# A change to a kernel

A Trainium2 kernel in raw Bass. Each change is traced through the code before it is run; then its result is given, and at the end why.

## The inputs

From the reference program:

~~~python
kernel_name = 'mk_cond_seq_d2_seqx_r8_a44a9b'
~~~

The reference program's inputs, by name, type and shape:

~~~text
x: float32 [16, 128, 128]
cond_1024: float32 [16, 128]
mask_BxS_bk1: bool [16, 128]
L0_cond_norm1_w: float32 [128]
L0_cond_film1_w: float32 [128, 256]
L0_cond_film1_b: float32 [256]
L0_cond_q_w: float32 [128, 128]
L0_cond_q_b: float32 [128]
L0_cond_k_w: float32 [128, 128]
L0_cond_k_b: float32 [128]
L0_cond_v_w: float32 [128, 128]
L0_cond_v_b: float32 [128]
L0_cond_proj_w: float32 [128, 128]
L0_cond_proj_b: float32 [128]
L0_cond_norm2_w: float32 [128]
L0_cond_film2_w: float32 [128, 256]
L0_cond_film2_b: float32 [256]
L0_cond_mlp_w1: float32 [128, 512]
L0_cond_mlp_b1: float32 [512]
L0_cond_mlp_w2: float32 [512, 128]
L0_cond_mlp_b2: float32 [128]
L1_cond_qkv_w: float32 [384, 128]
L1_cond_qkv_b: float32 [384]
L1_cond_proj_w: float32 [128, 128]
L1_cond_proj_b: float32 [128]
L1_cond_fc1_w: float32 [512, 128]
L1_cond_fc1_b: float32 [512]
L1_cond_fc2_w: float32 [128, 512]
L1_cond_fc2_b: float32 [128]
L1_cond_ada_w: float32 [768, 128]
L1_cond_ada_b: float32 [768]
~~~

## The kernel

This version passes the check below. Parts that the changes do not touch are left out, as marked.

~~~python
from contextlib import ExitStack
import concourse.bass as bass
from concourse import mybir
F32 = mybir.dt.float32
F32R = mybir.dt.float32r
BF16 = mybir.dt.bfloat16
I32 = mybir.dt.int32
ALU = mybir.AluOpType
ACT = mybir.ActivationFunctionType
AX = mybir.AxisListType
B, N, C = 16, 128, 128
H, HD = 16, 8
F = 4 * C
FC = F // C
G = 4
EPS = 1e-6
MASKED = -1e9
MASK_ROW, MAX_ROW = 1, 2
TILE, STEP = 32, 4
LEAD = 7
S_BANK = (0, 1, 0, 4)
T_BANK = (2, 5, 2, 3)
UP_BANK = (5, 2, 3, 0, 1) + (4, 2, 3, 0, 1) * 3
DOWN_BANK = (5, 7)
_W = [("cond", B), ("film1", 2 * C), ("film2", 2 * C), ("cols0", 16), ("qt", C), ("kt", C), ("vt", C),
      ("proj", C), ("x_end", 0), ("mlp1", F), ("mlp2", F), ("m_end", 0), ("ada", 6 * C),
      ("cols1", 16), ("q1", C), ("k1", C), ("v1", C), ("proj1", C), ("fc1", F), ("fc2", F)]
W_AT, _n = {}, 0
for _name, _size in _W:
    W_AT[_name] = _n
    _n += _size
W_ALL = _n
_R = [("proj_b", C), ("mlp_b2", C), ("proj1_b", C), ("fc2_b", C), ("gate_b", 2 * C)]
# ... lines 34 to 37 left out
R_ALL = _n
def build(nc, x, weights, rows, mask, gates, out):
    with ExitStack() as ctx:
        def sb(name, shape, dt=F32):
            return ctx.enter_context(nc.sbuf_tensor(name, shape, dt))
        def sem(name):
            return ctx.enter_context(nc.semaphore(name))
        W = sb("W", [128, W_ALL])
        R = sb("R", [128, R_ALL])
        xs = sb("xs", [N, B, C])
# ... lines 48 to 61 left out
        hT = [sb(f"hT{u}", [C, G, N]) for u in range(2)]
        scale = sb("scale", [C, 4, B])
        shift = sb("shift", [C, 4, B])
# ... lines 65 to 67 left out
        v0 = [flat[:, 1024 + 520 * u:1024 + 520 * u + 516].rearrange("p (g c) -> p g c", g=G) for u in range(2)]
        folded = flat[:, 2064:2064 + 2 * C + 3]
        wvp, key_row, key_mat, query_key, query_bias = (folded[:, a:b] for a, b in (
            (0, C + 1), (C, C + 1), (C + 1, 2 * C + 1), (2 * C + 1, 2 * C + 2), (2 * C + 2, 2 * C + 3)))
# ... lines 72 to 77 left out
        bias_a = sb("bias_a", [N, C])
# ... lines 79 to 94 left out
        aug_rows = nc.dram_tensor("aug_rows", (3, B, N), F32, kind="Internal").ap()
# ... lines 96 to 101 left out
        vx = [sb(f"vx{u}", [N, G, 8 * 64]) for u in range(2)]
# ... lines 103 to 109 left out
        attn = [sb(f"attn{u}", [N, C]) for u in range(2)]
        gated = [sb(f"gated{u}", [N, C]) for u in range(2)]
        ps = ctx.enter_context(nc.psum_tensor("ps", [128, 8, 512], F32))
        def bank(i):
            return ps[:, i, :].rearrange("p (g n) -> p g n", g=G)
        def w(name, size=C, at=0):
            a = W_AT[name] + at
            return W[:, a:a + size]
        def row(name, size=C, at=0):
            a = R_AT[name] + at
            return R[:, a:a + size]
        def col(name, j):
            return w(name, 1, j)
        COL = {"q_b": 0, "k_b": 1, "v_b": 2, "n1": 3, "n2": 4, "film1": 5, "film2": 7, "mlp_b1": 9}
        COL1 = {"ada": 0, "v_b": 6, "fc1": 7, "q_b": 11, "k_b": 12}
        names = """x_in0 x_in1 x_in2 x_in3 w_film w_attn0 w_ada w_mlp0 w_block1 rows_in mask_in mask_rin gate_out gate_in y_out
            ident_ok half_ok spare_ok stats_ok fold_mm fold_ok qcol_ok a_xa a_true a_first a_TA a_sq0 a_ms0 a_sq a_ms a_xd a_hd film_mm film_one film_ok silu_e silu_one silu_ok
            ada_mm ada_ok gate_ok  wvp_mm wvp_ok bias_ok bcol_ok pbias_ok zero_ok pad_zero aug_ok aug_out aug_in maskb_ok c_vinit
            a_pow a_xn a_xb a_T a_h a_Q a_K a_V a_qT a_kT a_v a_S a_max a_exp a_PT a_pT a_PV a_rden a_res
            b_pow b_xn b_xb b_T b_h b_M1 b_gelu b_M2 b_res
            c_pow c_xb c_gp c_xc c_Tx c_h c_Q c_K c_V c_q c_k c_v c_qs c_ks c_vh
# ... lines 131 to 133 left out
        PER_GROUP = 2 * G + 2
        def stats_end(k, g):
            n = G * k + g
            return PER_GROUP * (n - 1)
        K_BANK = (7, 6, 6, 6)
        V_BANK = (4, 6, 6, 6)
        block = ctx.enter_context(nc.Block())
        @block.sync
        def _(sp):
            for g in range(2):
                sp.dma_start(xs[:, G * g:G * g + G], x[:, G * g:G * g + G]).then_inc(s[f"x_in{g}"], 16)
            sp.dma_start(R[:, :], rows.partition_broadcast(128)).then_inc(s["rows_in"], 16)
            for g in range(2, 4):
                sp.dma_start(xs[:, G * g:G * g + G], x[:, G * g:G * g + G]).then_inc(s[f"x_in{g}"], 16)
            for n, (a, b) in enumerate((("ada", "q1"), ("mlp1", "m_end"), ("q1", None))):
                a, b = W_AT[a], W_AT[b] if b else W_ALL
                sp.dma_start(W[:, a:b], weights[:, a:b]).then_inc(s[("w_ada", "w_mlp0", "w_block1")[n]], 16)
            sp.dma_start(mask_i, mask.rearrange("b n -> (b n)").partition_broadcast(128)).then_inc(s["mask_in"], 16)
            zeros = gate[:, B // 2:B].rearrange("n b g c -> n (b g c)")
            sp.wait_ge(s["zero_ok"], 1)
            for to in (q_pad, k_pad):
                sp.dma_start(to[:].rearrange("p t b n -> p t (b n)"), zeros.unsqueeze(1).broadcast_to((128, 4, B * N)))\
                    .then_inc(s["pad_zero"], 16)
            for to in vx:
                sp.dma_start(to[:].rearrange("n b z -> n (b z)"), zeros).then_inc(s["pad_zero"], 16)
            sp.wait_ge(s["pad_zero"], 64)
            sp.wait_ge(s["aug_ok"], 3)
            sp.dma_start(aug_rows.rearrange("k b n -> b k n"), aug[:]).then_inc(s["aug_out"], 16)
            sp.wait_ge(s["aug_out"], 16)
            for k, (to, at) in enumerate(((q_pad, MASK_ROW), (k_pad, MASK_ROW), (k_pad, MAX_ROW))):
                sp.dma_start(to[at:128:TILE].rearrange("r t b n -> r t (b n)"),
                             aug_rows[k].rearrange("b n -> (b n)").partition_broadcast(4).unsqueeze(1)
                             .broadcast_to((4, 4, B * N))).then_inc(s["aug_in"], 16)
            sp.wait_ge(s["gate_ok"], 1)
            sp.dma_start(gates, gate_rows[:].rearrange("b g c -> b (g c)")).then_inc(s["gate_out"], 16)
            sp.wait_ge(s["gate_out"], 16)
            sp.wait_ge(s["maskb_ok"], 1)
            sp.dma_start(gate[:], gates.rearrange("b f -> (b f)").partition_broadcast(128)).then_inc(s["gate_in"], 16)
            def spread(to, of, g, signal):
                sp.dma_start(to[0:128:STEP, :, G * g:G * g + G], of[:]).then_inc(s[signal], 16)
            def spread_q(g):
                sp.wait_ge(s["c_q"], g + 1)
                spread(q_pad, q_sb, g, "c_qs")
            def spread_k(g):
                sp.wait_ge(s["c_k"], g + 1)
                spread(k_pad, k_sb, g, "c_ks")
            def shift(b):
                sp.wait_ge(s["c_nm"], b + 1)
                sp.dma_start(q_pad[MAX_ROW:128:TILE, :, b], nmT[b % 2][:]).then_inc(s["c_nms" + "01"[b % 2]], 16)
            spread_q(0)
            spread_k(0)
            for b in range(B):
                if b and b % G == 0 and b // G + 1 < B // G:
                    spread_q(b // G + 1)
                if b % G == 1 and b // G + 1 < B // G:
                    spread_k(b // G + 1)
                shift(b)
                if b == 0:
                    spread_q(1)
            for n, (b, size) in enumerate(((0, G), (G, G), (2 * G, G), (3 * G, 2), (B - 2, 1), (B - 1, 1))):
                sp.wait_ge(s["d_res"], n + 1)
                sp.dma_start(out[:, b:b + size], xs[:, b:b + size]).then_inc(s["y_out"], 16)
            sp.wait_ge(s["y_out"], 6 * 16)
        @block.tensor
        def _(pe):
            mm = nc.tensor.matmul
            def transposes(dst, src, signal):
                for j in range(G):
                    ins = nc.tensor.transpose(dst[:, j], src[:, j], ident[:])
                ins.then_inc(signal, 1)
            def warm(n):
                for _ in range(n):
                    mm(ps[:, 3, 0:N], ident[:], ident[:], start=True, stop=True, skip_group_check=True)
            def a_first_norm():
                for j in range(G):
                    pe.wait_ge(s[("a_xn", "a_xd")[j % 2]], j // 2 + 1)
                    ins = nc.tensor.transpose(bank(0 if j < 2 else 4)[:, j], xn[0][:, j], ident[:])
                    if j % 2:
                        ins.then_inc(s[("a_TA", "a_T")[j // 2]], 1)
            def a_first_query():
                pe.wait_ge(s["fold_ok"], 1)
                for half in range(2):
                    pe.wait_ge(s[("a_hd", "a_h")[half]], 1)
                    ins = mm(ps[:, 1, 2 * N * half:2 * N * half + 2 * N], key_mat, hT[0][:, 2 * half:2 * half + 2],
                             start=True, stop=True, skip_group_check=True)
                ins.then_inc(s["a_Q"], 1)
            def a_norm(g):
                pe.wait_ge(s["a_xn"], g + 2)
                transposes(bank(0), xn[g % 2], s["a_T"])
            def a_query(g):
                pe.wait_ge(s["a_h"], g + 1)
                pe.wait_ge(s["a_qT"], g)
                mm(ps[:, 1, :], key_mat, hT[g % 2][:], start=True, stop=True).then_inc(s["a_Q"], 1)
            def a_value(g):
                pe.wait_ge(s["wvp_ok"], 1)
                if g:
                    pe.wait_ge(s["a_v"], g)
                for j in range(G):
                    to = ps[:, 3, 129 * j:129 * j + 129] if j < 3 else ps[:, 2, 0:129]
                    ins = mm(to, hT[g % 2][:, j], wvp, start=True, stop=True, skip_group_check=True)
                ins.then_inc(s["a_V"], 1)
            def a_scores(g):
                u = g % 2
                pe.wait_ge(s["a_qT"], g + 1)
                for j in range(G):
                    ins = mm(bank(4 + 3 * u)[:, j], qT[u][:, j], hT[u][:, j], start=True, stop=True, skip_group_check=True)
                ins.then_inc(s["a_S"], 1)
                pe.wait_ge(s["a_v"], g + 1)
            def a_turn(g):
                pe.wait_ge(s["a_exp"], G * (g + 1))
                transposes(bank(5), p0[g % 2], s["a_PT"])
            def a_weighted(g):
                pe.wait_ge(s["a_pT"], g + 1)
                if g:
                    pe.wait_ge(s["a_res"], G * g)
                for j in range(G):
                    ins = mm(bank(6)[:, j], pT0[g % 2][:, j], v0[g % 2][:, j, 0:C], start=True, stop=True, skip_group_check=True)
                ins.then_inc(s["a_PV"], 1)
            def m_norm(p, g, t_bank):
                pe.wait_ge(s[p + "xn"], g + 1)
                if g:
                    pe.wait_ge(s[p + "h"], g)
                transposes(bank(t_bank), xn[g % 2], s[p + "T"])
            def b_up(g, fs=range(FC)):
                for f in fs:
                    if f == 0:
                        pe.wait_ge(s["b_h"], g + 1)
                    if g:
                        pe.wait_ge(s["b_gelu"], FC * (g - 1) + f + 1)
                    mm(ps[:, f, :], w("mlp1", C, C * f), hT[g % 2][:], start=True, stop=True).then_inc(s["b_M1"], 1)
            def b_down(g, js=range(G)):
                pe.wait_ge(s["b_gelu"], FC * (g + 1))
                if g:
                    pe.wait_ge(s["b_res"], g)
                for j in js:
                    for f in range(FC):
                        ins = mm(bank(5)[:, j], hid[g % 2][:, f, j], w("mlp2", C, C * f),
                                 start=(f == 0), stop=(f == FC - 1), skip_group_check=True)
                    if j == G - 1:
                        ins.then_inc(s["b_M2"], 1)
# ... lines 274 to 292 left out
            def d_last(j, o_bank):
                pe.wait_ge(s["d_w2"], j - 1)
                for f in range(FC):
                    ins = mm(bank(o_bank)[:, j], hid[1][:, f, j], hc[j % 2][:, f], start=(f == 0), stop=(f == FC - 1),
                             skip_group_check=True)
                ins.then_inc(s["d_M2"], 1)
            def turn_x(b):
                pe.wait_ge(s["c_xc"], b + 1)
                if b < LEAD + 1:
                    dst = ps[:, 6, N * (b % G):N * (b % G) + N]
                else:
                    dst = ps[:, 7, 2 * N:3 * N]
                nc.tensor.transpose(dst, xc[b % 4][:], ident[:]).then_inc(s["c_Tx"], 1)
            def project_q(g):
                pe.wait_ge(s["c_h"], G * (g + 1))
                mm(ps[:, 6, :], w("q1"), hc[g % 2][:], start=True, stop=True).then_inc(s["c_Q"], 1)
            def project_k(g):
                mm(ps[:, K_BANK[g], :], w("k1"), hc[g % 2][:], start=True, stop=True).then_inc(s["c_K"], 1)
            def project_v(g):
                for j in range(G):
                    ins = mm(bank(V_BANK[g])[:, j], hc[g % 2][:, j], w("v1"), start=True, stop=True,
                             skip_group_check=True)
                ins.then_inc(s["c_V"], 1)
            def second_value(half):
                if half:
                    pe.wait_ge(s["c_vh"], 1)
                for j in (2 * half, 2 * half + 1):
                    mm(ps[:, 7, N * (j % 2):N * (j % 2) + N], hc[1][:, j], w("v1"), start=True, stop=True,
                       skip_group_check=True)
            def heads(held, moved, b, r, t, to):
                some = slice(TILE * r, TILE * r + TILE)
                return mm(bank(to)[:, t], held[some, t, b], moved[some, t, b], start=True, stop=True, skip_group_check=True)
            def score(b, r, t, to):
                return heads(q_pad, k_pad, b, r, t, to)
            def score_t(b, r, t, to):
                return heads(k_pad, q_pad, b, r, t, to)
            def whole_scores(b):
                for t in range(4):
                    for r in range(4):
                        ins = score(b, r, t, r)
                        if t == 3 and r % 2:
                            ins.then_inc(s["c_S"], 1)
            def whole_scores_t(b):
                for t in range(4):
                    for r in range(4):
                        ins = score_t(b, r, t, r)
                        if t == 3 and r > 1:
                            ins.then_inc(s["c_T"], 1)
# ... lines 341 to 349 left out
            def shifted(b):
                pe.wait_ge(s["c_nms" + "01"[b % 2]], 16 * (b // 2 + 1))
# ... lines 352 to 360 left out
            def second_slot(b):
                if b == 2:
                    pe.wait_ge(s["c_v"], 1)
                    pe.wait_ge(s["b_res"], 4)
                pe.wait_ge(s["c_max"], 4 * b + 1)
                pe.wait_ge(s["c_exp"], 4 * (b - 2) + 1)
                slot(b, 1)
            def turn_maxima(b):
                pe.wait_ge(s["c_max"], 4 * b + 4)
                nc.tensor.transpose(ps[0:16, 6 if b else 7, 3 * N:4 * N], nm[b % 2][:], ident[:]).then_inc(s["c_NT"], 1)
# ... lines 371 to 379 left out
            def back_a(b):
                pe.wait_ge(s["c_oT"], 2 * b + 2)
                if b:
                    pe.wait_ge(s["c_on"], b)
                for e in range(2):
                    ins = nc.tensor.transpose(ps[:, 6, 128 * e:128 * e + 128], oT[b % 2][:, e], ident[:])
                ins.then_inc(s["c_T2"], 1)
            def back_b(b):
                pe.wait_ge(s["c_on"], b + 1)
                if b > 1:
                    pe.wait_ge(s["c_at"], b - 1)
                nc.tensor.transpose(ps[:, 7, N:2 * N], on[b % 2][:].rearrange("n h d -> n (h d)"), ident[:]).then_inc(s["c_T3"], 1)
            def back_c(b):
                pe.wait_ge(s["c_onT"], b + 1)
                mm(ps[:, 7, 0:C], onT[b % 2][:], w("proj1"), start=True, stop=True).then_inc(s["c_pr"], 1)
# ... lines 395 to 432 left out
            warm(10)
            pe.wait_ge(s["w_film"], 16)
            for j in range(4):
                ins = mm(ps[:, 7, B * j:B * j + B], w(("film1", "film2")[j // 2], C, C * (j % 2)), w("cond", B),
                         start=(j == 0), stop=True, skip_group_check=True)
            ins.then_inc(s["film_mm"], 1)
            warm(6)
            pe.wait_ge(s["w_attn0"], 16)
            pe.wait_ge(s["qcol_ok"], 1)
            at = 2 * N
# ... lines 443 to 447 left out
            a_first_norm()
            mm(ps[:, 5, 0:C], w("vt"), w("proj"), start=True, stop=True, skip_group_check=True).then_inc(s["wvp_mm"], 1)
            pe.wait_ge(s["bcol_ok"], 1)
            pe.wait_ge(s["fold_ok"], 1)
            mm(ps[:, 6, 0:C], bcol[:], w("proj"), start=True, stop=True, skip_group_check=True).then_inc(s["wvp_mm"], 1)
            a_first_query()
            pe.wait_ge(s["a_xa"], 1)
            a_norm(1)
            a_value(0)
            a_scores(0)
            for g in range(3):
                a_query(g + 1)
                a_value(g + 1)
                if g < 2:
                    a_norm(g + 2)
                if g == 0:
                    pe.wait_ge(s["bias_ok"], 1)
                a_turn(g)
                if g == 2:
                    m_norm("b_", 0, 4)
                a_scores(g + 1)
                a_weighted(g)
            pe.wait_ge(s["w_mlp0"], 16)
            b_up(0)
            a_turn(3)
# ... lines 473 to 482 left out
            pe.wait_ge(s["w_block1"], 16)
            pe.wait_ge(s["bcol_ok"], 2)
            mm(ps[:, 7, 3 * C:4 * C], bcol1[:], w("proj1"), start=False, stop=True, skip_group_check=True)\
                .then_inc(s["ada_mm"], 1)
# ... lines 487 to 585 left out
        def _(act):
            a = nc.scalar.activation
            act.dma_start(W[:, 0:W_AT["qt"]], weights[:, 0:W_AT["qt"]]).then_inc(s["w_film"], 16)
            act.dma_start(W[:, W_AT["qt"]:W_AT["x_end"]], weights[:, W_AT["qt"]:W_AT["x_end"]]).then_inc(s["w_attn0"], 16)
            act.dma_start(mask_ri[:], mask).then_inc(s["mask_rin"], 16)
            act.wait_ge(s["x_in0"], 16)
            for j in range(2, G):
                a(gtmp[:, j], xs[:, j], ACT.Square, accum_out=first_sum[:, j - 2:j - 1]).then_inc(s["a_sq0"], 1)
            act.wait_ge(s["w_film"], 16)
            a(cond_e[:], w("cond", B), ACT.Exp, scale=-1.0).then_inc(s["silu_e"], 1)
            def affine(p, g, k, src, js=range(G)):
                act.wait_ge(s[p + "T"], g + 1)
                for j in js:
                    b = G * g + j
                    ins = a(hT[g % 2][:, j], src[:, j], ACT.Identity, bias=shift[:, k, b:b + 1],
                            scale=scale[:, k, b:b + 1])
                ins.then_inc(s[p + "h"], 1)
            def a_q(g):
                act.wait_ge(s["a_Q"], g + 1)
                a(qT[g % 2], bank(1), ACT.Identity, bias=query_key).then_inc(s["a_qT"], 1)
            def a_v(g):
                act.wait_ge(s["a_V"], g + 1)
                a(v0[g % 2][:, 0:3], ps[:, 3, 0:387].rearrange("n (b c) -> n b c", b=3), ACT.Copy)
                a(v0[g % 2][:, 3], ps[:, 2, 0:129], ACT.Copy).then_inc(s["a_v"], 1)
            def a_exp(g):
                u = g % 2
                act.wait_ge(s["a_true"], 2 * g + 2)
                for j in range(G):
                    a(p0[u][:, j], bank(4 + 3 * u)[:, j], ACT.Exp, bias=emax[:, u, j:j + 1],
                      accum_out=aden[:, u, j:j + 1]).then_inc(s["a_exp"], 1)
            act.wait_ge(s["x_in1"], 16)
            act.wait_ge(s["a_sq0"], 2)
            for j in range(G):
                a(gtmp[:, j], xs[:, G + j], ACT.Square, accum_out=square_sum[:, j:j + 1]).then_inc(s["a_sq"], 1)
            act.wait_ge(s["fold_mm"], 1)
            a(folded[:, C:2 * C + 3], ps[:, 6, 2 * N:3 * N + 3], ACT.Copy, scale=C ** -0.5).then_inc(s["fold_ok"], 1)
            act.wait_ge(s["film_ok"], 1)
            affine("a_", 0, 0, bank(4), range(2, G))
            act.wait_ge(s["wvp_mm"], 1)
            a(wvp[:, 0:C], ps[:, 5, 0:C], ACT.Copy).then_inc(s["wvp_ok"], 1)
            act.wait_ge(s["a_pow"], 2)
            for j in range(2, G):
                ins = a(xn[1][:, j], xs[:, G + j], ACT.Copy, scale=rstd[:, 0, G + j:G + j + 1])
            ins.then_inc(s["a_xa"], 1)
            a_q(0)
            affine("a_", 1, 0, bank(0))
            a_v(0)
            a_exp(0)
            for g in range(1, 4):
                a_q(g)
                a_v(g)
                if g < 3:
                    affine("a_", g + 1, 0, bank(0))
                else:
                    affine("b_", 0, 1, bank(4))
                a_exp(g)
            def b_gelus(g, fs=range(FC)):
                for f in fs:
                    act.wait_ge(s["b_M1"], FC * g + f + 1)
                    if g > 1:
                        act.wait_ge(s["b_M2"], g - 1)
                    a(hid[g % 2][:, f], bank(f), ACT.Gelu, bias=col("cols0", COL["mlp_b1"] + f)).then_inc(s["b_gelu"], 1)
            b_gelus(0)
            affine("b_", 1, 1, bank(4))
# ... lines 650 to 654 left out
            def front_h(b):
                act.wait_ge(s["c_Tx"], {0: G, G: LEAD + 1}.get(b, b + 1))
                act.wait_ge(s["ada_ok"], 1)
                src = ps[:, 6, N * (b % G):N * (b % G) + N] if b < LEAD + 1 else ps[:, 7, 2 * N:3 * N]
                a(hc[b // G % 2][:, b % G], src, ACT.Identity, bias=shift[:, 2, b:b + 1],
                  scale=scale[:, 2, b:b + 1]).then_inc(s["c_h"], 1)
            def front_k(g):
                act.wait_ge(s["c_K"], g + 1)
                if g:
                    act.wait_ge(s["c_ks"], 16 * g)
                a(k_sb[:], bank(K_BANK[g]), ACT.Identity, bias=col("cols1", COL1["k_b"])).then_inc(s["c_k"], 1)
            def second_v(half):
                v = ps[:, 7, 0:2 * N].rearrange("n (a k d) -> n a k d", k=2, d=HD)
                slots = vx[1][:].rearrange("n b (a z) -> n (b a) z", z=64)[:, 16 * half:16 * half + 16]
                for k in range(2):
                    ins = a(slots[:, :, 48 * k:48 * k + HD], v[:, :, k], ACT.Copy)
                ins.then_inc(s["c_v" if half else "c_vh"], 1)
            def front_v(g):
                act.wait_ge(s["c_V"], g + 1 if g < 2 else g)
                v = ps[:, V_BANK[g], :].rearrange("n (a k d) -> n a k d", k=2, d=HD)
                slots = vx[g % 2][:].rearrange("n b (a z) -> n (b a) z", z=64)
                for k in range(2):
                    ins = a(slots[:, :, 48 * k:48 * k + HD], v[:, :, k], ACT.Copy)
                ins.then_inc(s["c_v"], 1)
            def weights_of(b, r, of):
                act.wait_ge(s["c_T"], 2 * b + (1 if b < B - 2 and r > 1 or r == 2 else 2))
                a(pT[b % 2][:, r], bank(of), ACT.Exp, scale=HD ** -0.5).then_inc(s["c_exp"], 1)
            def turned_o(b):
                act.wait_ge(s["c_T3"], b + 1)
                if b:
                    act.wait_ge(s["c_pr"], b)
                else:
                    act.wait_ge(s["c_Tx"], LEAD + 6)
                a(onT[b % 2][:], ps[:, 7, N:2 * N], ACT.Copy).then_inc(s["c_onT"], 1)
            def back_o(b):
                act.wait_ge(s["c_PV"], b + 1)
                for e in range(2):
                    a(oT[b % 2][:, e], ps[:, 7, N * e:N * e + N], ACT.Copy).then_inc(s["c_oT"], 1)
            def projected(b):
                act.wait_ge(s["c_pr"], b + 1)
                if b > 1:
                    act.wait_ge(s["c_ga"], b - 1)
                a(attn[b % 2][:], ps[:, 7, 0:C], ACT.Copy).then_inc(s["c_at"], 1)
# ... lines 698 to 739 left out
            def last_exps(b):
                for r in (2, 3, 0, 1):
                    weights_of(b, r, r)
# ... lines 743 to 764 left out
        def _(dve):
# ... lines 766 to 768 left out
            def statistics(k, g):
                ok = s["stats_ok"]
                base = stats_end(k, g) - PER_GROUP
                if base:
                    dve.wait_ge(ok, base)
                for j in range(G):
                    v.bn_stats(bn[:, j], xs[:, G * g + j]).then_inc(ok, 1)
                for j in range(G):
                    dve.wait_ge(ok, base + j + 1)
                    v.bn_aggr(agg[:, j], bn[:, j]).then_inc(ok, 1)
                ve = var_eps[:, k, G * g:G * g + G]
                dve.wait_ge(ok, base + 2 * G)
                if k < 2:
                    v.tensor_tensor(mean_sq[:], agg[:, :, 0], agg[:, :, 0], ALU.mult).then_inc(ok, 1)
                    dve.wait_ge(ok, base + 2 * G + 1)
                    v.scalar_tensor_tensor(out=ve, in0=agg[:, :, 1], scalar=EPS, in1=mean_sq[:], op0=ALU.add, op1=ALU.add)\
                        .then_inc(ok, 1)
                else:
                    v.tensor_copy(mean[:, 0, G * g:G * g + G], agg[:, :, 0]).then_inc(ok, 1)
                    v.tensor_scalar(ve, agg[:, :, 1], EPS, None, ALU.add).then_inc(ok, 1)
# ... lines 789 to 795 left out
                                          ALU.subtract, ALU.mult)
                ins.then_inc(s["d_xn"], 1)
            def film(k):
                dve.wait_ge(s["film_mm"], 1)
                c, n = (("film1", "n1"), ("film2", "n2"))[k]
                v.tensor_scalar(scale[:, k, :], ps[:, 7, 2 * B * k:2 * B * k + B], col("cols0", COL[c]), 1.0,
                                ALU.add, ALU.add).then_inc(s["film_one"], 1)
                v.tensor_scalar(shift[:, k, :], ps[:, 7, 2 * B * k + B:2 * B * k + 2 * B],
                                col("cols0", COL[c] + 1), None, ALU.add).then_inc(s["film_one"], 1)
                dve.wait_ge(s["film_one"], 2 * k + 2)
                v.tensor_scalar(scale[:, k, :], scale[:, k, :], col("cols0", COL[n]), None, ALU.mult)\
                    .then_inc(s["film_ok"], 1)
            dve.wait_ge(s["x_in0"], 16)
            for j in range(2):
                v.bn_stats(bn[:, j], xs[:, j]).then_inc(s["a_first"], 1)
            for j in range(2):
                dve.wait_ge(s["a_first"], j + 1)
# ... lines 813 to 820 left out
            for j in (1, 3):
                v.tensor_scalar(xn[0][:, j], xs[:, j], rstd[:, 0, j:j + 1], None, ALU.mult).then_inc(s["a_xd"], 1)
            dve.wait_ge(s["a_TA"], 1)
            dve.wait_ge(s["film_ok"], 1)
            for j in range(2):
                ins = v.tensor_scalar(hT[0][:, j], bank(0)[:, j], scale[:, 0, j:j + 1], shift[:, 0, j:j + 1],
                                      ALU.mult, ALU.add)
            ins.then_inc(s["a_hd"], 1)
            film(1)
            dve.wait_ge(s["silu_e"], 1)
            v.tensor_scalar(cond_s[:], cond_e[:], 1.0, None, ALU.add).then_inc(s["silu_one"], 1)
            dve.wait_ge(s["silu_one"], 1)
            v.reciprocal(cond_r[:], cond_s[:]).then_inc(s["silu_one"], 1)
            dve.wait_ge(s["silu_one"], 2)
            v.tensor_tensor(silu[:], w("cond", B), cond_r[:], ALU.mult).then_inc(s["silu_ok"], 1)
            dve.wait_ge(s["wvp_mm"], 2)
            dve.wait_ge(s["rows_in"], 16)
            v.tensor_tensor(bias_a[:], ps[:, 6, 0:C], row("proj_b"), ALU.add).then_inc(s["bias_ok"], 1)
            dve.wait_ge(s["x_in2"], 16)
            statistics(0, 2)
            def a_max(g):
                u = g % 2
                dve.wait_ge(s["a_S"], g + 1)
                v.tensor_reduce(amax[:, u, :], bank(4 + 3 * u), AX.X, ALU.max, negate=True).then_inc(s["a_max"], 1)
                dve.wait_ge(s["a_max"], g + 1)
                dve.wait_ge(s["a_v"], g + 1)
                row_term = v0[u][:, :, C]
                v.scalar_tensor_tensor(out=amax[:, u, :], in0=amax[:, u, :], scalar=query_bias, in1=row_term,
                                       op0=ALU.subtract, op1=ALU.subtract).then_inc(s["a_true"], 1)
                dve.wait_ge(s["a_true"], 2 * g + 1)
                v.scalar_tensor_tensor(out=emax[:, u, :], in0=amax[:, u, :], scalar=query_bias, in1=row_term,
                                       op0=ALU.add, op1=ALU.add).then_inc(s["a_true"], 1)
            def a_turn(g):
                dve.wait_ge(s["a_PT"], g + 1)
                v.tensor_copy(pT0[g % 2][:], bank(5)).then_inc(s["a_pT"], 1)
            def a_residual(g):
                u = g % 2
                dve.wait_ge(s["a_exp"], G * (g + 1))
                v.reciprocal(arden[:, u, :], aden[:, u, :]).then_inc(s["a_rden"], 1)
                dve.wait_ge(s["a_rden"], g + 1)
                dve.wait_ge(s["a_xb"], g + 1)
                dve.wait_ge(s["a_PV"], g + 1)
                for j in range(G):
                    b = G * g + j
                    v.scalar_tensor_tensor(out=xs[:, b], in0=bank(6)[:, j], scalar=arden[:, u, j:j + 1], in1=xb[:, b],
                                           op0=ALU.mult, op1=ALU.add).then_inc(s["a_res"], 1)
            dve.wait_ge(s["x_in3"], 16)
            statistics(0, 3)
            a_max(0)
            for g in range(4):
                if g == 3:
                    statistics(1, 2)
                a_turn(g)
                if g in (1, 2):
                    statistics(1, g - 1)
                if g < 3:
                    a_max(g + 1)
                a_residual(g)
                dve.wait_ge(s["a_res"], G * (g + 1))
            statistics(1, 3)
            def b_residual(g):
                b = G * g
                dve.wait_ge(s["b_M2"], g + 1)
                dve.wait_ge(s["b_xb"], g + 1)
                v.tensor_tensor(xs[:, b:b + G], bank(5), xb[:, b:b + G], ALU.add).then_inc(s["b_res"], 1)
                dve.wait_ge(s["b_res"], g + 1)
            def d_residual(g, j, n):
# ... lines 888 to 913 left out
            def maximum(b, r, of):
                dve.wait_ge(s["c_S"], 2 * b + 1 + r // 2)
                v.tensor_reduce(nm[b % 2][:, 4 * r:4 * r + 4], bank(of), AX.X, ALU.max, negate=True).then_inc(s["c_max"], 1)
            def turned_max(b):
                dve.wait_ge(s["c_NT"], b + 1)
                v.tensor_copy(nmT[b % 2][:], ps[0:16, 6 if b else 7, 3 * N:4 * N]).then_inc(s["c_nm"], 1)
# ... lines 920 to 926 left out
            def next_statistics(b):
                dve.wait_ge(s["c_res"], b + 1)
                v.bn_stats(bn_c[:, b % 2], xs[:, b]).then_inc(s["c_st"], 1)
                dve.wait_ge(s["c_st"], 2 * b + 1)
                v.bn_aggr(stat[:, b], bn_c[:, b % 2]).then_inc(s["c_st"], 1)
# ... lines 932 to 943 left out
            def sums(b):
                dve.wait_ge(s["c_PV"], b + 1)
                v.tensor_copy(oT[b % 2][:].rearrange("c e n -> c (e n)"), ps[:, 4, 0:2 * N]).then_inc(s["c_oT"], 2)
# ... lines 947 to 997 left out
        def _(pool):
# ... lines 999 to 1005 left out
            def root(k, g, signal):
                if k == 0 and g == 0:
                    pool.wait_ge(s["a_sq0"], 2)
                    p.tensor_scalar(var_eps[:, 0, 2:G], first_sum[:], 1.0 / C, EPS, ALU.mult, ALU.add).then_inc(s["a_ms0"], 1)
                    pool.wait_ge(s["a_ms0"], 1)
                    pool.wait_ge(s["a_first"], 6)
                elif k == 0 and g == 1:
                    pool.wait_ge(s["a_sq"], G)
                    p.tensor_scalar(var_eps[:, 0, G:2 * G], square_sum[:], 1.0 / C, EPS, ALU.mult, ALU.add).then_inc(s["a_ms"], 1)
                    pool.wait_ge(s["a_ms"], 1)
                elif k < 3:
                    pool.wait_ge(s["stats_ok"], stats_end(k, g))
                else:
                    pool.wait_ge(s["c_st"], 2 * G * (g + 1))
                    p.tensor_scalar(var_eps[:, k, G * g:G * g + G], stat[:, G * g:G * g + G, 1], 1.0, EPS, ALU.mult, ALU.add)\
                        .then_inc(s["d_var"], 1)
                    pool.wait_ge(s["d_var"], g + 1)
                pool.wait_ge(s["half_ok"], 1)
                p.tensor_tensor(rstd[:, k, G * g:G * g + G], var_eps[:, k, G * g:G * g + G], half[:, 0:G], ALU.pow)\
                    .then_inc(signal, 1)
            def bias_add(g, bias, signal):
                b = G * g
                p.tensor_tensor(xb[:, b:b + G], xs[:, b:b + G], bias.unsqueeze(1).broadcast_to((N, G, C)), ALU.add)\
                    .then_inc(signal, 1)
            def norm(k, g, p_, js=range(G)):
                root(k, g, s[p_ + "pow"])
                pool.wait_ge(s[p_ + "pow"], g + 1)
                if g > 1:
                    pool.wait_ge(s[p_ + "T"], g - 1)
                elif k == 1:
                    pool.wait_ge(s["a_T"], g + 3)
                for j in js:
                    b = G * g + j
                    ins = p.tensor_scalar(xn[g % 2][:, j], xs[:, b], rstd[:, k, b:b + 1], 0.0, ALU.mult, ALU.add)
                ins.then_inc(s[p_ + "xn"], 1)
            pool.wait_ge(s["ident_ok"], 2)
            pool.wait_ge(s["w_film"], 16)
            p.tensor_scalar(qcol[:], ident[:], 0.0, col("cols0", COL["q_b"]), ALU.mult, ALU.add).then_inc(s["qcol_ok"], 1)
            p.tensor_scalar(bcol[:], ident[:], 0.0, col("cols0", COL["v_b"]), ALU.mult, ALU.add).then_inc(s["bcol_ok"], 1)
            root(0, 0, s["a_pow"])
            pool.wait_ge(s["a_pow"], 1)
            for j in (0, 2):
                p.tensor_scalar(xn[0][:, j], xs[:, j], rstd[:, 0, j:j + 1], 0.0, ALU.mult, ALU.add).then_inc(s["a_xn"], 1)
            norm(0, 1, "a_", range(2))
            pool.wait_ge(s["bias_ok"], 1)
            bias_add(0, bias_a[:], s["a_xb"])
            norm(0, 2, "a_")
            bias_add(1, bias_a[:], s["a_xb"])
            norm(0, 3, "a_")
            bias_add(2, bias_a[:], s["a_xb"])
            bias_add(3, bias_a[:], s["a_xb"])
            def next_bias(g):
                pool.wait_ge(s["a_res"], G * (g + 1))
                bias_add(g, row("mlp_b2"), s["b_xb"])
            pool.wait_ge(s["rows_in"], 16)
            norm(1, 0, "b_")
            next_bias(0)
            pool.wait_ge(s["w_ada"], 16)
            p.tensor_scalar(bcol1[:], ident[:], 0.0, col("cols1", COL1["v_b"]), ALU.mult, ALU.add).then_inc(s["bcol_ok"], 1)
            pool.wait_ge(s["mask_rin"], 16)
            p.tensor_scalar(aug[:, 0, :], mask_ri[:], 1.0, 0.0, ALU.mult, ALU.add).then_inc(s["aug_ok"], 1)
            p.tensor_scalar(aug[:, 1, :], mask_ri[:], -MASKED, MASKED, ALU.mult, ALU.add).then_inc(s["aug_ok"], 1)
            norm(1, 1, "b_")
            next_bias(1)
            pool.wait_ge(s["mask_in"], 16)
            p.tensor_scalar(mask_b[:].rearrange("p b n -> p (b n)"), mask_i, 1.0, 0.0,
                            ALU.mult, ALU.add).then_inc(s["maskb_ok"], 1)
            norm(1, 2, "b_")
            next_bias(2)
            norm(1, 3, "b_")
            next_bias(3)
            pool.wait_ge(s["pad_zero"], 64)
            for t in vx:
                for k in range(2):
                    z = t[:].rearrange("n b (a z) -> n (b a) z", z=64)[:, :, 48 * k + HD:48 * k + HD + 1]
                    ins = p.memset(z, 1.0)
                ins.then_inc(s["c_vinit"], 1)
            def front_x(b):
                pool.wait_ge(s["c_pow"], b // G + 1)
                if b > 3:
                    pool.wait_ge(s["c_Tx"], b - 3)
                p.tensor_scalar(xc[b % 4][:], xs[:, b], mean[:, 0, b:b + 1], rstd[:, 2, b:b + 1], ALU.subtract, ALU.mult)\
                    .then_inc(s["c_xc"], 1)
            def prepare(b):
                p.tensor_tensor(gtmp[:, b % 2], gate[:, b, 0, :], pbias1[:], ALU.mult).then_inc(s["c_gp"], 1)
                pool.wait_ge(s["c_gp"], b + 1)
                p.tensor_tensor(xb[:, b], xs[:, b], gtmp[:, b % 2], ALU.add).then_inc(s["c_xb"], 1)
            def residual(b):
                pool.wait_ge(s["c_at"], b + 1)
                p.tensor_tensor(gated[b % 2][:], attn[b % 2][:], gate[:, b, 0, :], ALU.mult).then_inc(s["c_ga"], 1)
                pool.wait_ge(s["c_ga"], b + 1)
                pool.wait_ge(s["c_xb"], b + 1)
                p.tensor_tensor(xs[:, b], gated[b % 2][:], xb[:, b], ALU.add).then_inc(s["c_res"], 1)
            for b in range(LEAD + 1):
                if b % G == 0:
                    root(2, b // G, s["c_pow"])
                front_x(b)
            pool.wait_ge(s["gate_in"], 16)
            pool.wait_ge(s["pbias_ok"], 1)
            def d_bias(g):
                b = G * g
# ... lines 1107 to 1109 left out
                pool.wait_ge(s["d_gp"], g + 1)
                p.tensor_tensor(xb[:, b:b + G], xs[:, b:b + G], gtmp[:], ALU.add).then_inc(s["d_xb"], 1)
                pool.wait_ge(s["d_xb"], g + 1)
            def first_norm(g):
                pool.wait_ge(s["d_pow"], g + 1)
                for j in range(G):
                    b = G * g + j
                    ins = p.tensor_scalar(xn[g][:, j], xs[:, b], stat[:, b, 0:1], rstd[:, 3, b:b + 1], ALU.subtract, ALU.mult)
                ins.then_inc(s["d_xn"], 1)
# ... lines 1119 to 1151 left out
def kernel(**inputs):
# ... lines 1153 to 1158 left out
    def columns(*vectors):
        cols = np.concatenate([v.reshape(-1, 128) for v in vectors]).T
        return np.concatenate([cols, np.zeros((128, 16 - cols.shape[1]), np.float32)], axis=1)
# ... lines 1162 to 1184 left out
    aps = [nc.dram_tensor(n, v.shape, mybir.dt.from_np(v.dtype), kind="ExternalInput").ap() for n, v in in_map.items()]
    gates = nc.dram_tensor("gates", (B, 2 * C), F32, kind="Internal").ap()
    out = nc.dram_tensor("out", (N, B, C), F32, kind="ExternalOutput").ap()
# ... lines 1188 to 1191 left out
~~~

## The check

Each version is built for the chip and then run in the instruction-level simulator with its race detector on. The run must end, and the outputs must be finite and agree with the reference within bounds. A version can fail by a data race, a semaphore race, a deadlock, NaN or inf, wrong values, a read of memory that it has not written, or a refusal by the build. The simulator fills memory that was never written with NaN and refuses most reads of bytes that still belong to an earlier tile.

## Change 1, to the kernel above

~~~diff
--- before.py
+++ after.py
@@ -110,6 +110,7 @@
         attn = [sb(f"attn{u}", [N, C]) for u in range(2)]
         gated = [sb(f"gated{u}", [N, C]) for u in range(2)]
         ps = ctx.enter_context(nc.psum_tensor("ps", [128, 8, 512], F32))
+        a_products = ps.rearrange("p b n -> p (b n)")[:, 3 * 512 - 129:3 * 512 + 387].rearrange("p (g c) -> p g c", g=G)
         def bank(i):
             return ps[:, i, :].rearrange("p (g n) -> p g n", g=G)
         def w(name, size=C, at=0):
@@ -124,7 +125,7 @@
         COL1 = {"ada": 0, "v_b": 6, "fc1": 7, "q_b": 11, "k_b": 12}
         names = """x_in0 x_in1 x_in2 x_in3 w_film w_attn0 w_ada w_mlp0 w_block1 rows_in mask_in mask_rin gate_out gate_in y_out
             ident_ok half_ok spare_ok stats_ok fold_mm fold_ok qcol_ok a_xa a_true a_first a_TA a_sq0 a_ms0 a_sq a_ms a_xd a_hd film_mm film_one film_ok silu_e silu_one silu_ok
-            ada_mm ada_ok gate_ok  wvp_mm wvp_ok bias_ok bcol_ok pbias_ok zero_ok pad_zero aug_ok aug_out aug_in maskb_ok c_vinit
+            ada_mm ada_ok gate_ok  wvp_mm wvp_ok bias_ok bcol_ok pbias_ok zero_ok pad_zero aug_ok aug_out aug_in maskb_ok c_vinit c_vzero
             a_pow a_xn a_xb a_T a_h a_Q a_K a_V a_qT a_kT a_v a_S a_max a_exp a_PT a_pT a_PV a_rden a_res
             b_pow b_xn b_xb b_T b_h b_M1 b_gelu b_M2 b_res
             c_pow c_xb c_gp c_xc c_Tx c_h c_Q c_K c_V c_q c_k c_v c_qs c_ks c_vh
@@ -135,16 +136,20 @@
         def stats_end(k, g):
             n = G * k + g
             return PER_GROUP * (n - 1)
+        FILM_BANK = (2, 7)
         K_BANK = (7, 6, 6, 6)
         V_BANK = (4, 6, 6, 6)
         block = ctx.enter_context(nc.Block())
         @block.sync
         def _(sp):
-            for g in range(2):
+            def load_x(g):
                 sp.dma_start(xs[:, G * g:G * g + G], x[:, G * g:G * g + G]).then_inc(s[f"x_in{g}"], 16)
+            load_x(0)
+            sp.dma_start(W[:, W_AT["qt"]:W_AT["x_end"]], weights[:, W_AT["qt"]:W_AT["x_end"]]).then_inc(s["w_attn0"], 16)
+            load_x(1)
+            load_x(2)
             sp.dma_start(R[:, :], rows.partition_broadcast(128)).then_inc(s["rows_in"], 16)
-            for g in range(2, 4):
-                sp.dma_start(xs[:, G * g:G * g + G], x[:, G * g:G * g + G]).then_inc(s[f"x_in{g}"], 16)
+            load_x(3)
             for n, (a, b) in enumerate((("ada", "q1"), ("mlp1", "m_end"), ("q1", None))):
                 a, b = W_AT[a], W_AT[b] if b else W_ALL
                 sp.dma_start(W[:, a:b], weights[:, a:b]).then_inc(s[("w_ada", "w_mlp0", "w_block1")[n]], 16)
@@ -154,9 +159,7 @@
             for to in (q_pad, k_pad):
                 sp.dma_start(to[:].rearrange("p t b n -> p t (b n)"), zeros.unsqueeze(1).broadcast_to((128, 4, B * N)))\
                     .then_inc(s["pad_zero"], 16)
-            for to in vx:
-                sp.dma_start(to[:].rearrange("n b z -> n (b z)"), zeros).then_inc(s["pad_zero"], 16)
-            sp.wait_ge(s["pad_zero"], 64)
+            sp.wait_ge(s["pad_zero"], 32)
             sp.wait_ge(s["aug_ok"], 3)
             sp.dma_start(aug_rows.rearrange("k b n -> b k n"), aug[:]).then_inc(s["aug_out"], 16)
             sp.wait_ge(s["aug_out"], 16)
@@ -224,21 +227,21 @@
                 pe.wait_ge(s["a_h"], g + 1)
                 pe.wait_ge(s["a_qT"], g)
                 mm(ps[:, 1, :], key_mat, hT[g % 2][:], start=True, stop=True).then_inc(s["a_Q"], 1)
-            def a_value(g):
+            def a_value(g, js=range(G)):
                 pe.wait_ge(s["wvp_ok"], 1)
                 if g:
                     pe.wait_ge(s["a_v"], g)
-                for j in range(G):
-                    to = ps[:, 3, 129 * j:129 * j + 129] if j < 3 else ps[:, 2, 0:129]
-                    ins = mm(to, hT[g % 2][:, j], wvp, start=True, stop=True, skip_group_check=True)
-                ins.then_inc(s["a_V"], 1)
+                    pe.wait_ge(s["a_true"], 2 * g)
+                for j in js:
+                    ins = mm(a_products[:, j], hT[g % 2][:, j], wvp, start=True, stop=True, skip_group_check=True)
+                    if j == G - 1:
+                        ins.then_inc(s["a_V"], 1)
             def a_scores(g):
                 u = g % 2
                 pe.wait_ge(s["a_qT"], g + 1)
                 for j in range(G):
                     ins = mm(bank(4 + 3 * u)[:, j], qT[u][:, j], hT[u][:, j], start=True, stop=True, skip_group_check=True)
                 ins.then_inc(s["a_S"], 1)
-                pe.wait_ge(s["a_v"], g + 1)
             def a_turn(g):
                 pe.wait_ge(s["a_exp"], G * (g + 1))
                 transposes(bank(5), p0[g % 2], s["a_PT"])
@@ -260,6 +263,9 @@
                         pe.wait_ge(s["b_h"], g + 1)
                     if g:
                         pe.wait_ge(s["b_gelu"], FC * (g - 1) + f + 1)
+                    elif f == 2:
+                        pe.wait_ge(s["a_true"], 8)
+                        pe.wait_ge(s["a_v"], 4)
                     mm(ps[:, f, :], w("mlp1", C, C * f), hT[g % 2][:], start=True, stop=True).then_inc(s["b_M1"], 1)
             def b_down(g, js=range(G)):
                 pe.wait_ge(s["b_gelu"], FC * (g + 1))
@@ -433,10 +439,11 @@
             warm(10)
             pe.wait_ge(s["w_film"], 16)
             for j in range(4):
-                ins = mm(ps[:, 7, B * j:B * j + B], w(("film1", "film2")[j // 2], C, C * (j % 2)), w("cond", B),
-                         start=(j == 0), stop=True, skip_group_check=True)
-            ins.then_inc(s["film_mm"], 1)
-            warm(6)
+                ins = mm(ps[:, FILM_BANK[j // 2], B * j:B * j + B], w(("film1", "film2")[j // 2], C, C * (j % 2)),
+                         w("cond", B), start=True, stop=True, skip_group_check=True)
+                if j % 2:
+                    ins.then_inc(s["film_mm"], 1)
+            warm(2)
             pe.wait_ge(s["w_attn0"], 16)
             pe.wait_ge(s["qcol_ok"], 1)
             at = 2 * N
@@ -451,22 +458,24 @@
             pe.wait_ge(s["fold_ok"], 1)
             mm(ps[:, 6, 0:C], bcol[:], w("proj"), start=True, stop=True, skip_group_check=True).then_inc(s["wvp_mm"], 1)
             a_first_query()
+            a_value(0, range(2))
             pe.wait_ge(s["a_xa"], 1)
             a_norm(1)
-            a_value(0)
-            a_scores(0)
-            for g in range(3):
-                a_query(g + 1)
-                a_value(g + 1)
-                if g < 2:
-                    a_norm(g + 2)
-                if g == 0:
+            a_value(0, range(2, G))
+            for g in range(4):
+                a_scores(g)
+                if g == 1:
                     pe.wait_ge(s["bias_ok"], 1)
-                a_turn(g)
+                if g:
+                    a_weighted(g - 1)
+                if g < 3:
+                    a_query(g + 1)
+                    a_value(g + 1)
+                    if g < 2:
+                        a_norm(g + 2)
+                    a_turn(g)
                 if g == 2:
                     m_norm("b_", 0, 4)
-                a_scores(g + 1)
-                a_weighted(g)
             pe.wait_ge(s["w_mlp0"], 16)
             b_up(0)
             a_turn(3)
@@ -586,7 +595,6 @@
         def _(act):
             a = nc.scalar.activation
             act.dma_start(W[:, 0:W_AT["qt"]], weights[:, 0:W_AT["qt"]]).then_inc(s["w_film"], 16)
-            act.dma_start(W[:, W_AT["qt"]:W_AT["x_end"]], weights[:, W_AT["qt"]:W_AT["x_end"]]).then_inc(s["w_attn0"], 16)
             act.dma_start(mask_ri[:], mask).then_inc(s["mask_rin"], 16)
             act.wait_ge(s["x_in0"], 16)
             for j in range(2, G):
@@ -605,8 +613,7 @@
                 a(qT[g % 2], bank(1), ACT.Identity, bias=query_key).then_inc(s["a_qT"], 1)
             def a_v(g):
                 act.wait_ge(s["a_V"], g + 1)
-                a(v0[g % 2][:, 0:3], ps[:, 3, 0:387].rearrange("n (b c) -> n b c", b=3), ACT.Copy)
-                a(v0[g % 2][:, 3], ps[:, 2, 0:129], ACT.Copy).then_inc(s["a_v"], 1)
+                a(v0[g % 2][:], a_products, ACT.Copy).then_inc(s["a_v"], 1)
             def a_exp(g):
                 u = g % 2
                 act.wait_ge(s["a_true"], 2 * g + 2)
@@ -630,15 +637,16 @@
             a_q(0)
             affine("a_", 1, 0, bank(0))
             a_v(0)
-            a_exp(0)
-            for g in range(1, 4):
-                a_q(g)
-                a_v(g)
+            for g in range(4):
+                a_exp(g)
                 if g < 3:
-                    affine("a_", g + 1, 0, bank(0))
-                else:
+                    a_q(g + 1)
+                if g < 2:
+                    affine("a_", g + 2, 0, bank(0))
+                if g < 3:
+                    a_v(g + 1)
+                if g == 2:
                     affine("b_", 0, 1, bank(4))
-                a_exp(g)
             def b_gelus(g, fs=range(FC)):
                 for f in fs:
                     act.wait_ge(s["b_M1"], FC * g + f + 1)
@@ -796,11 +804,11 @@
                                           ALU.subtract, ALU.mult)
                 ins.then_inc(s["d_xn"], 1)
             def film(k):
-                dve.wait_ge(s["film_mm"], 1)
+                dve.wait_ge(s["film_mm"], k + 1)
                 c, n = (("film1", "n1"), ("film2", "n2"))[k]
-                v.tensor_scalar(scale[:, k, :], ps[:, 7, 2 * B * k:2 * B * k + B], col("cols0", COL[c]), 1.0,
+                v.tensor_scalar(scale[:, k, :], ps[:, FILM_BANK[k], 2 * B * k:2 * B * k + B], col("cols0", COL[c]), 1.0,
                                 ALU.add, ALU.add).then_inc(s["film_one"], 1)
-                v.tensor_scalar(shift[:, k, :], ps[:, 7, 2 * B * k + B:2 * B * k + 2 * B],
+                v.tensor_scalar(shift[:, k, :], ps[:, FILM_BANK[k], 2 * B * k + B:2 * B * k + 2 * B],
                                 col("cols0", COL[c] + 1), None, ALU.add).then_inc(s["film_one"], 1)
                 dve.wait_ge(s["film_one"], 2 * k + 2)
                 v.tensor_scalar(scale[:, k, :], scale[:, k, :], col("cols0", COL[n]), None, ALU.mult)\
@@ -826,6 +834,11 @@
                 ins = v.tensor_scalar(hT[0][:, j], bank(0)[:, j], scale[:, 0, j:j + 1], shift[:, 0, j:j + 1],
                                       ALU.mult, ALU.add)
             ins.then_inc(s["a_hd"], 1)
+            dve.wait_ge(s["x_in2"], 16)
+            statistics(0, 2)
+            dve.wait_ge(s["wvp_mm"], 2)
+            dve.wait_ge(s["rows_in"], 16)
+            v.tensor_tensor(bias_a[:], ps[:, 6, 0:C], row("proj_b"), ALU.add).then_inc(s["bias_ok"], 1)
             film(1)
             dve.wait_ge(s["silu_e"], 1)
             v.tensor_scalar(cond_s[:], cond_e[:], 1.0, None, ALU.add).then_inc(s["silu_one"], 1)
@@ -833,18 +846,13 @@
             v.reciprocal(cond_r[:], cond_s[:]).then_inc(s["silu_one"], 1)
             dve.wait_ge(s["silu_one"], 2)
             v.tensor_tensor(silu[:], w("cond", B), cond_r[:], ALU.mult).then_inc(s["silu_ok"], 1)
-            dve.wait_ge(s["wvp_mm"], 2)
-            dve.wait_ge(s["rows_in"], 16)
-            v.tensor_tensor(bias_a[:], ps[:, 6, 0:C], row("proj_b"), ALU.add).then_inc(s["bias_ok"], 1)
-            dve.wait_ge(s["x_in2"], 16)
-            statistics(0, 2)
             def a_max(g):
                 u = g % 2
                 dve.wait_ge(s["a_S"], g + 1)
                 v.tensor_reduce(amax[:, u, :], bank(4 + 3 * u), AX.X, ALU.max, negate=True).then_inc(s["a_max"], 1)
                 dve.wait_ge(s["a_max"], g + 1)
                 dve.wait_ge(s["a_v"], g + 1)
-                row_term = v0[u][:, :, C]
+                row_term = a_products[:, :, C]
                 v.scalar_tensor_tensor(out=amax[:, u, :], in0=amax[:, u, :], scalar=query_bias, in1=row_term,
                                        op0=ALU.subtract, op1=ALU.subtract).then_inc(s["a_true"], 1)
                 dve.wait_ge(s["a_true"], 2 * g + 1)
@@ -864,19 +872,18 @@
                     b = G * g + j
                     v.scalar_tensor_tensor(out=xs[:, b], in0=bank(6)[:, j], scalar=arden[:, u, j:j + 1], in1=xb[:, b],
                                            op0=ALU.mult, op1=ALU.add).then_inc(s["a_res"], 1)
+            a_max(0)
             dve.wait_ge(s["x_in3"], 16)
             statistics(0, 3)
-            a_max(0)
-            for g in range(4):
-                if g == 3:
-                    statistics(1, 2)
+            a_turn(0)
+            for g in range(1, 4):
+                a_max(g)
+                a_residual(g - 1)
+                dve.wait_ge(s["a_res"], G * g)
+                statistics(1, g - 1)
                 a_turn(g)
-                if g in (1, 2):
-                    statistics(1, g - 1)
-                if g < 3:
-                    a_max(g + 1)
-                a_residual(g)
-                dve.wait_ge(s["a_res"], G * (g + 1))
+            a_residual(3)
+            dve.wait_ge(s["a_res"], 4 * G)
             statistics(1, 3)
             def b_residual(g):
                 b = G * g
@@ -1047,13 +1054,12 @@
             for j in (0, 2):
                 p.tensor_scalar(xn[0][:, j], xs[:, j], rstd[:, 0, j:j + 1], 0.0, ALU.mult, ALU.add).then_inc(s["a_xn"], 1)
             norm(0, 1, "a_", range(2))
+            norm(0, 2, "a_")
             pool.wait_ge(s["bias_ok"], 1)
             bias_add(0, bias_a[:], s["a_xb"])
-            norm(0, 2, "a_")
-            bias_add(1, bias_a[:], s["a_xb"])
             norm(0, 3, "a_")
-            bias_add(2, bias_a[:], s["a_xb"])
-            bias_add(3, bias_a[:], s["a_xb"])
+            for g in range(1, 4):
+                bias_add(g, bias_a[:], s["a_xb"])
             def next_bias(g):
                 pool.wait_ge(s["a_res"], G * (g + 1))
                 bias_add(g, row("mlp_b2"), s["b_xb"])
@@ -1074,12 +1080,15 @@
             next_bias(2)
             norm(1, 3, "b_")
             next_bias(3)
-            pool.wait_ge(s["pad_zero"], 64)
-            for t in vx:
-                for k in range(2):
-                    z = t[:].rearrange("n b (a z) -> n (b a) z", z=64)[:, :, 48 * k + HD:48 * k + HD + 1]
-                    ins = p.memset(z, 1.0)
-                ins.then_inc(s["c_vinit"], 1)
+            def clear_v():
+                for u in range(2):
+                    p.memset(vx[u][:].rearrange("n b z -> n (b z)"), 0.0).then_inc(s["c_vzero"], 1)
+                for u, t in enumerate(vx):
+                    pool.wait_ge(s["c_vzero"], u + 1)
+                    for k in range(2):
+                        z = t[:].rearrange("n b (a z) -> n (b a) z", z=64)[:, :, 48 * k + HD:48 * k + HD + 1]
+                        ins = p.memset(z, 1.0)
+                    ins.then_inc(s["c_vinit"], 1)
             def front_x(b):
                 pool.wait_ge(s["c_pow"], b // G + 1)
                 if b > 3:
@@ -1097,6 +1106,8 @@
                 pool.wait_ge(s["c_xb"], b + 1)
                 p.tensor_tensor(xs[:, b], gated[b % 2][:], xb[:, b], ALU.add).then_inc(s["c_res"], 1)
             for b in range(LEAD + 1):
+                if b == G:
+                    clear_v()
                 if b % G == 0:
                     root(2, b // G, s["c_pow"])
                 front_x(b)
~~~

### Trace

1. The hunks in the diff's order:
- `a_products`: new PSUM view, flat columns 1407 to 1922, four blocks of 129.
- Names: adds `c_vzero`. `FILM_BANK = (2, 7)`.
- sync: `x`, `w_attn0` and `R` loads reordered; the `vx` zero DMAs are gone and the `pad_zero` wait falls to 32.
- tensor: `a_value` takes `js` and a wait on `a_true`; `a_scores` loses its `a_v` wait; `b_up` gains two waits at `f == 2`; film products split over two banks; `warm(2)`; group loop reordered.
- scalar: `w_attn0` DMA moved away; one copy in `a_v`; loop reordered.
- vector: `film` waits `k + 1`; `statistics(0, 2)`, `bias_a`, row term and group loop move.
- gpsimd: norm and bias order; `clear_v` does the zeroing with memsets, after four `front_x`.

2. `a_products` geometry. 3*512-129 = 1407, which is bank 2 column 383. Block 0 is bank 2 columns 383..511; blocks 1, 2, 3 are bank 3 columns 0..128, 129..257, 258..386. Does a matmul cross a bank? No: the edge falls exactly between blocks 0 and 1. The Trainium skill's PSUM page limits one matmul output to one bank, which holds. Its advanced page allows one instruction to read several banks, so the `a_v` copy is legal. `v0` is 4 by 129, the same shape.

3. The row term moves to PSUM: `row_term = a_products[:, :, C]`, columns 511 of bank 2 and 128, 257, 386 of bank 3, shape [128, 4]. The other tensor input `amax` is in SBUF, so there is one PSUM tensor input, which is legal. The bytes are written by `a_value`; VectorE waits `a_v` at g+1, which follows `a_V`. ScalarE has finished reading those banks by then, so the two readers do not collide.

4. Can `a_value` overwrite a bank still being read? `a_value(1)` waits `a_v` 1 and `a_true` 2; `a_value(2)` waits 2 and 4; `a_value(3)` waits 3 and 6. `a_true` rises twice per group and its second increment belongs to the last read of the row term. The tail is `b_up(0)`, which writes banks 2 and 3 at f = 2, 3; it waits `a_true` 8 and `a_v` 4. All overwrites are guarded.

5. Film. Products j = 0, 1 go to bank 2 columns 0..31; j = 2, 3 to bank 7 columns 32..63; `film(k)` reads `2*B*k` of its own bank. `start=True` on each clears bits only, and nothing accumulates. `film_mm` reaches 1 at j = 1 and 2 at j = 3. The first `a_value(0)` write to bank 2 comes after `a_first_query`, which waits `a_hd`; VectorE reached that after `film_ok` 1, so the bank 2 read is over. Bank 7 is next written by `a_scores(1)`, which PE issues after `a_turn(0)` waits `a_exp` 4; `a_exp(0)` waits `a_true` 2, issued after `film(1)` waited `film_one` 4. Closed.

6. Early value products. `a_value(0, range(2))` reads `hT[0][:, 0:2]` (from `a_hd`) and `wvp`, guarded by `wvp_ok`. Does ScalarE need later PE work to raise `wvp_ok`? It needs `a_T` 1, `film_ok` and `wvp_mm` 1, all issued earlier by PE. The second half contains j = 3 and raises `a_V` once. No cycle.

7. PE loop by hand.
- g=0: `a_scores(0)` waits `a_qT` 1; `a_query(1)` waits `a_h` 2; `a_value(1)` waits `a_true` 2; `a_norm(2)` waits `a_xn` 4; `a_turn(0)` waits `a_exp` 4.
- g=1: `a_scores(1)` waits `a_qT` 2, `bias_ok`, `a_weighted(0)` waits `a_pT` 1; then query 2, value 2, norm 3 (`a_xn` 5), turn 1.
- g=3: scores 3, `a_weighted(2)` with `a_res` 8.

VectorE issues `a_max(0)`, `statistics(0, 3)`, `a_turn(0)`, `a_max(1)`, `a_residual(0)`, `statistics(1, 0)`, `a_turn(1)`. `a_residual(0)` needs `a_PV` 1, which PE issues before anything needing `a_turn(1)`. At g=3 `a_max(3)` needs `a_S` 4, whose PE waits are met by ScalarE's `a_q(3)` after `a_exp(2)`. The order is acyclic.

8. `m_norm("b_", 0, 4)` at g=2 waits `b_xn` 1, hence `stats_ok` 30, the end of `statistics(1, 0)`. The bases run 0, 10, 20, 30, 40, 50 for (0,2), (0,3), (1,0), (1,1), (1,2), (1,3), and the new VectorE order is exactly that. Bank 4 was last read by `a_exp(2)`, covered by `a_turn(2)` waiting `a_exp` 12.

9. Does moving `statistics(0, 2)` up overwrite `bn` or `agg` in use? VectorE has waited `a_TA`, which needs `a_xn` 1, `a_pow` 1 and, on Pool, `a_first` 6. The first group's uses are finished.

10. SBUF reuse. ScalarE's `a_v(g+1)` writes `v0[(g+1)%2]`, last read by `a_weighted(g-1)`: PE issues that before `a_value(g+1)`, and the PSUM and TensorE pages state that matmuls complete in program order, so `a_V` covers it. `affine("a_", g+2)` rewrites `hT[g%2]` after `a_exp(g)`, hence after `a_S` g+1; `a_V` g+1 was waited too. `b_` affine 0 follows `a_exp(2)` alike. `aden[0]` is rewritten by `a_exp(2)`, gated by `a_true` 6, after the reciprocal of `a_residual(0)`. `pT0[0]` is rewritten by turn 2 after `a_PV` 1. All close.

11. Banks 5, 6 and 0. `a_turn(g+1)` follows `a_weighted(g)`, which waits `a_pT` g+1. Bank 6's bias read is covered by `bias_ok` before `a_weighted(0)`, and later groups by `a_res`. In the group loop, bank 0's transposes follow `a_query`, which waits `a_h`.

12. Pool. `norm(0, 2)` before `bias_add(0)` waits `stats_ok` 10 and `a_T` 1; PE raises that in `a_first_norm`. `bias_ok` comes from VectorE without Pool's later work. `norm(0, 3)` needs `stats_ok` 20, issued after `a_max(0)`, which does not need it.

13. `clear_v`. Zero memsets raise `c_vzero` to 1 and 2, and each ones memset waits u+1, so the zeroing of its buffer is complete. The only visible `pad_zero` waits are 32 on sync and the removed 64. The consumer of `c_vinit` and any other `pad_zero` wait are in left-out lines. `front_v` writes `vx` with no printed wait on `c_vinit`, so that ordering is not judged. The later `c_vinit` needs `c_pow` 1, thus `b_residual(0)`; no printed line makes that depend on `c_vinit`.

14. Loads: `w_attn0` still rises by 16 once and its reader waits 16. The `gate_in` overwrite still follows both zero reads through 32.

15. Weighing: no printed fault. The riskiest new access is the PSUM read of `row_term` against the next `a_value`, closed by `pe.wait_ge(s["a_true"], 2 * g)`. The remaining risk is the unseen `c_vinit` and `pad_zero` waits. The forecast is a pass.

Verdict before the run: it passes the check (chance of passing: 80 in 100).

### Result

The version passed the check.

## Why change 1 passed

A near version failed with a data race:

~~~text
PsumBankConflict: PSUM bank conflict (core 0): DVE READ(ps) and the earlier Activation READ(ps) both use PSUM bank 2, partitions 0-31, and nothing orders them: the earlier instruction is Activation instruction #21 and engine DVE is only synchronized with Activation instructions through #16.
Prior Instruction I-1804 : ACT Activation wait:S[a_V]>=1 out=[dt.float32@shared_set+1024:[[4096, 128], [1, 516]]] in=[dt.float32@ps_set+1407:[[4096, 128], [1, 516]], 0, 1, 0] func=ActivationFunctionType.Copy  update:S[a_v]++1
[cut]
~~~

From that version to this one:

~~~diff
--- before.py
+++ after.py
@@ -852,5 +852,5 @@
                 v.tensor_reduce(amax[:, u, :], bank(4 + 3 * u), AX.X, ALU.max, negate=True).then_inc(s["a_max"], 1)
                 dve.wait_ge(s["a_max"], g + 1)
-                dve.wait_ge(s["a_V"], g + 1)
+                dve.wait_ge(s["a_v"], g + 1)
                 row_term = a_products[:, :, C]
                 v.scalar_tensor_tensor(out=amax[:, u, :], in0=amax[:, u, :], scalar=query_bias, in1=row_term,
~~~

The easiest place to break is the moved row term. Before, `row_term = v0[u][:, :, C]` was an SBUF value that ScalarE produces; now `row_term = a_products[:, :, C]` is read by VectorE straight from PSUM banks 2 and 3, the banks that ScalarE's `a(v0[g % 2][:], a_products, ACT.Copy)` reads at the same stage. The line that keeps it right is the retained `dve.wait_ge(s["a_v"], g + 1)`: the copy itself increments `a_v`, so VectorE starts its read only after the copy has completed.

The near version waited `a_V` there. That semaphore only says the products are written. The copy waits on the same `a_V`, so that wait puts neither reader after the other. The message names this copy (`wait:S[a_V]>=1`, input `ps_set+1407`, 516 elements) against a DVE read of `ps` in bank 2, with DVE synchronized only through Activation instruction #16 while the copy is #21. The DVE side is likely the first `scalar_tensor_tensor` of `a_max(0)`.

The deciding rule comes from the message and the Trainium skill's PSUM page alike: two engines may not use one bank and quadrant unordered, reads against reads included. On a chip such a pair, when the two accesses overlap in time, raises `PSUM_COLLISION` and can return wrong data; that was not run.

The trace in hindsight. Step 3 decided it: it found that `a_v` rises after ScalarE has read the banks, "so the two readers do not collide". Step 15 ranks the overwrite guarded by `a_true` as riskiest; the near run shows the read against read that step 3 had closed.

Step 6 is false in "all issued earlier by PE": `film_ok` is incremented by VectorE in `film`, and ScalarE's path to `wvp_ok` also waits `fold_mm`, `a_sq0`, `x_in1` and others. Its no-cycle finding stands.

Step 9 leans on the left-out lines behind `a_first` 6, and step 13's "thus `b_residual(0)`" on left-out statistics calls. The pass settles, for the simulator, the doubts about `c_vinit` and `pad_zero` waits.

To carry over. When a VectorE operand moves from an SBUF copy to the PSUM bank that ScalarE copies from, check that VectorE waits on the copy's own completion and not only on the matmul's, since two reads of one bank and quadrant also conflict.
